# Row-max split moved after the transpose, softmax-sum folding rebalanced over DVE and Pool, and the row-sum matmuls divided over two macro steps

A Trainium2 kernel in raw Bass, reviewed for correctness before it was run.

## The reference

~~~python
import numpy as np
import jax
import jax.numpy as jnp
def _softmax(x, axis=-1):
    return jax.nn.softmax(x, axis=axis)
def _gelu(x):
    return jax.nn.gelu(x, approximate=True)
def _silu(x):
    return jax.nn.silu(x)
def _sigmoid(x):
    return jax.nn.sigmoid(x)
def _layernorm(x, axis=-1, eps=1e-05):
    m = jnp.mean(x, axis=axis, keepdims=True)
    v = jnp.var(x, axis=axis, keepdims=True)
    return (x - m) / jnp.sqrt(v + eps)
def _scatter_add(tgt, idx, src, axis=0):
    return tgt.at[idx].add(src)
def _segment_sum(src, seg, n):
    return jax.ops.segment_sum(src, seg, n)
kernel_name = 'mk_xattn_seq_d1_seqx_r2_7c8501'
def setup_inputs(seed: int=0):
    np.random.seed(seed)
    _w = jnp.asarray
    def _rec_inputs():
        import jax
        import jax.numpy as jnp
        _rk = jax.random.key(seed)
        x = -0.0002928 + 1 * jax.random.normal(jax.random.fold_in(_rk, 1), (8, 512, 1024), jnp.float32)
        _lenS = 512 - jax.random.randint(jax.random.fold_in(_rk, 7), (8,), 0, max(1, 512 // 4) + 1, jnp.int32)
        _lenS2 = 512 - jax.random.randint(jax.random.fold_in(_rk, 8), (8,), 0, max(1, 512 // 4) + 1, jnp.int32)
        _ctx_2048P = jax.random.normal(jax.random.fold_in(_rk, 12), (8, 16, 1024), jnp.float32)
        _ctx_2048c = jax.random.dirichlet(jax.random.fold_in(_rk, 512), 0.3 * jnp.ones((16,), jnp.float32), (8, 512))
        _ctx_2048t = jnp.einsum('bsk,bkd->bsd', _ctx_2048c, _ctx_2048P)
        _ctx_2048t = _ctx_2048t * jax.lax.rsqrt(jnp.mean(jnp.square(_ctx_2048t)) + 1e-12) * 0.953939
        ctx_2048 = -1.39393e-06 + 0.999914 * (_ctx_2048t + 0.3 * jax.random.normal(jax.random.fold_in(_rk, 612), (8, 512, 1024), jnp.float32))
        _validS = jnp.arange(512)[None, :] < _lenS[:, None]
        _validS2 = jnp.arange(512)[None, :] < _lenS2[:, None]
        _causal = jnp.tril(jnp.ones((512, 512), dtype=bool))
        mask_Bx1x2048_bf1 = jnp.ones((8, 1, 1024), dtype=bool)
        return (x, ctx_2048, mask_Bx1x2048_bf1)
    x, ctx_2048, mask_Bx1x2048_bf1 = _rec_inputs()
    def _L0_xattn_setup():
        import jax, jax.numpy as jnp
        import numpy as np
        import math
        N_HEADS = 16
        EPS = 1e-05
        def _masked_instance_norm(x, mask):
            m = mask.astype(x.dtype)
            x = x * m
            n_valid = jnp.sum(m, axis=-1, keepdims=True)
            mean = jnp.sum(x, axis=-1, keepdims=True) / n_valid
            var = jnp.sum(x * x, axis=-1, keepdims=True) / n_valid - mean * mean
            x = (x - mean) / jnp.sqrt(jax.nn.relu(var) + EPS)
            return x * m
        key = jax.random.key(seed)
        ks = jax.random.split(key, 8)
        bs, c, t1, t2 = (2, 512, 1024, 1024)
        s = 1.0 / math.sqrt(c)
        return {'x': jax.random.normal(ks[0], (bs, c, t1), jnp.float32), 'mask': jnp.ones((bs, 1, t1), jnp.bool_), 'kv': jax.random.normal(ks[1], (bs, c, t2), jnp.float32), 'kv_mask': jnp.ones((bs, 1, t2), jnp.bool_), 'Wq': jax.random.normal(ks[2], (c, c), jnp.float32) * s, 'bq': jnp.zeros((c,), jnp.float32), 'Wk': jax.random.normal(ks[3], (c, c), jnp.float32) * s, 'bk': jnp.zeros((c,), jnp.float32), 'Wv': jax.random.normal(ks[4], (c, c), jnp.float32) * s, 'bv': jnp.zeros((c,), jnp.float32)}
    _L0_xattn_all = _L0_xattn_setup()
    _L0_xattn_in = {k: v for k, v in _L0_xattn_all.items() if k in ('Wq', 'bq', 'Wk', 'bk', 'Wv', 'bv')}
    del _L0_xattn_all
    return {'x': x, 'ctx_2048': ctx_2048, 'mask_Bx1x2048_bf1': mask_Bx1x2048_bf1, 'L0_xattn_Wq': _L0_xattn_in['Wq'], 'L0_xattn_bq': _L0_xattn_in['bq'], 'L0_xattn_Wk': _L0_xattn_in['Wk'], 'L0_xattn_bk': _L0_xattn_in['bk'], 'L0_xattn_Wv': _L0_xattn_in['Wv'], 'L0_xattn_bv': _L0_xattn_in['bv']}
def reference(x, ctx_2048, mask_Bx1x2048_bf1, L0_xattn_Wq, L0_xattn_bq, L0_xattn_Wk, L0_xattn_bk, L0_xattn_Wv, L0_xattn_bv):
    import jax
    import jax.numpy as jnp
    def _L0_xattn_ref(x, mask, kv, kv_mask, Wq, bq, Wk, bk, Wv, bv):
        import jax, jax.numpy as jnp
        import numpy as np
        import math
        N_HEADS = 16
        EPS = 1e-05
        def _masked_instance_norm(x, mask):
            m = mask.astype(x.dtype)
            x = x * m
            n_valid = jnp.sum(m, axis=-1, keepdims=True)
            mean = jnp.sum(x, axis=-1, keepdims=True) / n_valid
            var = jnp.sum(x * x, axis=-1, keepdims=True) / n_valid - mean * mean
            x = (x - mean) / jnp.sqrt(jax.nn.relu(var) + EPS)
            return x * m
        bs, c, t1 = x.shape
        h = N_HEADS
        d = c // h
        scale = 1.0 / math.sqrt(d)
        q = jnp.einsum('oc,bct->bot', Wq, x) + bq[None, :, None]
        k = jnp.einsum('oc,bct->bot', Wk, kv) + bk[None, :, None]
        v = jnp.einsum('oc,bct->bot', Wv, kv) + bv[None, :, None]
        q = q.reshape(bs, h, d, t1).transpose(0, 1, 3, 2)
        k = k.reshape(bs, h, d, -1)
        v = v.reshape(bs, h, d, -1).transpose(0, 1, 3, 2)
        attn = jnp.einsum('bhqd,bhdk->bhqk', q * scale, k)
        attn = jnp.where(kv_mask[:, :, None, :], attn, -jnp.inf)
        attn = jax.nn.softmax(attn, axis=-1)
        mean = jnp.einsum('bhqk,bhkd->bhqd', attn, v)
        ex2 = jnp.einsum('bhqk,bhkd->bhqd', attn, v * v)
        std = jnp.sqrt(jax.nn.relu(ex2 - mean * mean))
        mean = mean.transpose(0, 1, 3, 2).reshape(bs, c, t1)
        std = std.transpose(0, 1, 3, 2).reshape(bs, c, t1)
        xn = _masked_instance_norm(x, mask)
        out = (xn * std + mean) * mask.astype(x.dtype)
        return out
    x = _L0_xattn_ref(x, mask_Bx1x2048_bf1, ctx_2048, mask_Bx1x2048_bf1, L0_xattn_Wq, L0_xattn_bq, L0_xattn_Wk, L0_xattn_bk, L0_xattn_Wv, L0_xattn_bv)
    return x
_drawn_inputs = setup_inputs
def setup_inputs(seed=0):
    import zlib
    import numpy as np
    out = dict(_drawn_inputs(seed))
    spreads = {'L0_xattn_bq': (0.0, 0.281), 'L0_xattn_bk': (0.0, 0.8), 'L0_xattn_bv': (0.0, 0.1)}
    factors = {}
    for name, (base, spread) in spreads.items():
        noise = np.random.default_rng([zlib.crc32(name.encode()), seed]).standard_normal(out[name].shape)
        drawn = base * np.exp(spread * noise) if base else spread * noise
        out[name] = jnp.asarray(drawn.astype(out[name].dtype))
    for name, factor in factors.items():
        out[name] = (out[name] * factor).astype(out[name].dtype)
    return out
~~~

## The kernel before

This version passed the check below.

Parts that the change does not touch are left out, as marked.

~~~python
from contextlib import ExitStack
import concourse.bass as bass
from concourse import mybir
F32 = mybir.dt.float32
F32R = mybir.dt.float32r
U8 = mybir.dt.uint8
ALU = mybir.AluOpType
ACT = mybir.ActivationFunctionType
AX_X = mybir.AxisListType.X
P = 128
EPS = 1e-5
MASKED = 2.0 ** 127
def wait(eng, sem, value):
    if isinstance(value, int) and value <= 0:
        return
    eng.wait_ge(sem, value)
def settled_wait(eng, sem, value):
    wait(eng, sem, value)
    if not isinstance(value, int):
        eng.nop(nofuse=True)
class Maxima:
    HD = 32
    GH = P // HD
    QH = 512
    MASK_ROW, MAX_ROW, ROWS = 3 * HD, 3 * HD + 1, 3 * HD + 3
    MACROS = 8
    def __init__(self, nc, ctx, T, scratch):
        GH = self.GH
        self.KT = T // P
        self.scratch = scratch
        def sb(name, shape, dt):
            return ctx.enter_context(nc.sbuf_tensor(name, shape, dt))
        def psum(name, shape):
            return ctx.enter_context(nc.psum_tensor(name, shape, F32))
        def sem(name):
            return ctx.enter_context(nc.semaphore(name))
        self.q_sb = sb("q_sb", [P, GH, T], F32R)
        self.k_sb = sb("k_sb", [P, GH, T], F32R)
        self.negmax2 = sb("negmax2", [P, 2, 2, self.KT], F32)
        self.negmax = sb("negmax", [P, self.KT], F32)
        self.negmax_parts = sb("negmax_parts", [P, 2 * self.KT], F32)
        self.negmax_rows = sb("negmax_rows", [2 * self.KT, P], F32R)
        self.ones = sb("ones", [P, self.HD], F32)
        self.ident = sb("ident", [P, P], F32)
        self.qk_max = psum("qk_max", [P, T])
        self.pv = psum("pv", [P, 2, self.QH])
        self.ones_done = sem("ones_done")
        self.ident_in = sem("ident_in")
        self.qk_in = [sem(f"qk_in{i}") for i in range(GH)]
        self.maxrow_in = [sem(f"maxrow_in{i}") for i in range(GH)]
        self.max_ready = sem("max_ready")
        self.max_taken = sem("max_taken")
        self.negmax_done = sem("negmax_done")
        self.parts_hi = sem("parts_hi")
        self.parts_done = sem("parts_done")
        self.turned = sem("turned")
        self.rows_done = sem("rows_done")
        self.score_ready = sem("score_ready")
        self.pv_taken = sem("pv_taken")
    def constants(self, pool):
        pool.memset(self.q_sb[self.MASK_ROW:self.ROWS, :, :].bitcast(F32), 1.0).then_inc(self.ones_done, 1)
        pool.wait_ge(self.ones_done, 1)
        pool.memset(self.k_sb[self.MASK_ROW:self.ROWS, :, :].bitcast(F32), 1.0).then_inc(self.ones_done, 1)
        pool.wait_ge(self.ones_done, 2)
        pool.memset(self.ones[:, :], 1.0).then_inc(self.ones_done, 1)
    def load_qk(self, sp, g, j):
        GH, HD = self.GH, self.HD
        q_hi, q_lo, k_hi, k_lo, v_t, mask_f, mask_b = self.scratch
        gg, s = g + j // GH, j % GH
        rows = bass.ds(gg * P + s * HD, HD)
        wait(sp, self.score_ready, self.MACROS * (4 * g + j - GH + 1))
        for part, (q_src, k_src) in enumerate(((q_hi, k_hi), (q_hi, k_lo), (q_lo, k_hi))):
            at = slice(part * HD, (part + 1) * HD)
            sp.dma_start(self.q_sb[at, s, :].bitcast(F32), q_src[rows, :]).then_inc(self.qk_in[s], 16)
            sp.dma_start(self.k_sb[at, s, :].bitcast(F32), k_src[rows, :]).then_inc(self.qk_in[s], 16)
        sp.dma_start(self.k_sb[self.MASK_ROW:self.MASK_ROW + 1, s, :].bitcast(F32),
                     mask_b[bass.ds(gg, 1), :]).then_inc(self.qk_in[s], 16)
    def load_maxrow(self, sp, g, j):
        s = j % self.GH
        sp.wait_ge(self.rows_done, 4 * g + j + 1)
        for n in range(2):
            sp.dma_start(self.q_sb[self.MAX_ROW + n:self.MAX_ROW + n + 1, s, :].bitcast(F32).rearrange(
                             "a (t q) -> a t q", q=P),
                         self.negmax_rows[n * self.KT:(n + 1) * self.KT, :].bitcast(F32)
                         ).then_inc(self.maxrow_in[s], 16)
    def max_tile(self, pe, g, j, n, half):
        s = j % self.GH
        if n == 0 and half == 0:
            pe.wait_ge(self.qk_in[s], 7 * 16 * (g + j // self.GH + 1))
        wait(pe, self.max_taken, 2 * self.KT * (4 * g + j) + 2 * n + half - 1)
        cols = slice(half * self.QH, (half + 1) * self.QH)
        pe.matmul(self.qk_max[:, cols], self.q_sb[0:self.MAX_ROW, s, n * P:(n + 1) * P],
                  self.k_sb[0:self.MAX_ROW, s, cols], start=True, stop=True).then_inc(self.max_ready, 1)
    def turn(self, pe, g, j):
        pe.wait_ge(self.parts_done, 4 * g + j + 1)
        wait(pe, self.pv_taken, 2 * (4 * g + j - 1))
        pe.transpose(self.pv[0:2 * self.KT, 1, 0:P], self.negmax_parts[:, :], self.ident[:, :]
                     ).then_inc(self.turned, 1)
    def take_max(self, dve, g, j, n, half):
        head = 4 * g + j
        dve.wait_ge(self.max_ready, 2 * self.KT * head + 2 * n + half + 1)
        if n == 0 and half == 0:
            wait(dve, self.negmax_done, head - 1)
        dve.tensor_reduce(self.negmax2[:, j % 2, half, n:n + 1], self.qk_max[:, half * self.QH:(half + 1) * self.QH],
                          AX_X, ALU.max, negate=True).then_inc(self.max_taken, 1)
    def split_max(self, dve, g, j, step):
        head, KT = 4 * g + j, self.KT
        if step == 0:
            settled_wait(dve, self.max_taken, 2 * KT * (head + 1))
            wait(dve, self.parts_done, head)
            dve.tensor_tensor(self.negmax[:, :], self.negmax2[:, j % 2, 0, :], self.negmax2[:, j % 2, 1, :],
                              ALU.min).then_inc(self.negmax_done, 1)
        elif step == 1:
            dve.wait_ge(self.negmax_done, head + 1)
            wait(dve, self.turned, head)
            dve.tensor_copy(self.negmax_parts[:, 0:KT].bitcast(F32R), self.negmax[:, :]).then_inc(self.parts_hi, 1)
        else:
            dve.wait_ge(self.parts_hi, head + 1)
            dve.tensor_tensor(self.negmax_parts[:, KT:2 * KT].bitcast(F32R), self.negmax[:, :],
                              self.negmax_parts[:, 0:KT], ALU.subtract).then_inc(self.parts_done, 1)
    def take_rows(self, dve, g, j):
        head = 4 * g + j
        dve.wait_ge(self.turned, head + 1)
        if j:
            dve.wait_ge(self.maxrow_in[j - 1], 32 * (g + 1))
        dve.tensor_copy(self.negmax_rows[:, :], self.pv[0:2 * self.KT, 1, 0:P]).then_inc(self.rows_done, 1)
def project(nc, x, kv, mask, wqT, bq, wkT, bk, wvT, bv, ident_in, scratch, norm_ab, mx):
    B, C, T = x.shape
    CT = C // P
    TT = T // P
    HALF = 512
    NH = T // HALF
    HD = 32
    HEADS = C // HD
    BANKS = 4
    TILES = CT * NH
    TPB = 2 * TILES + TT
    MAX0, SPLIT0, TURN0, ROWS0, MAX1 = 2, 10, 11, 12, 12
    assert TPB % BANKS == 0 and CT == 4 and NH == 2
    q_hi, q_lo, k_hi, k_lo, v_t, mask_f, mask_b = scratch
    with ExitStack() as ctx:
        def sb(name, shape, dt):
            return ctx.enter_context(nc.sbuf_tensor(name, shape, dt))
        def sem(name):
            return ctx.enter_context(nc.semaphore(name))
        w_hi = sb("w_hi", [P, 3, CT, C], F32R)
        w_lo = sb("w_lo", [P, 3, CT, C], F32R)
# ... lines 148 to 151 left out
        out_lo = sb("out_lo", [P, 2, T], F32R)
        v_sb = sb("v_sb", [P, HEADS, TT, HD], F32)
        xm = sb("xm", [P, T], F32)
        mask_u8 = sb("mask_u8", [P, T], U8)
# ... lines 156 to 159 left out
        sq4 = sb("sq4", [P, CT], F32)
        sums = sb("sums", [P, B * CT], F32)
        sqs = sb("sqs", [P, B * CT], F32)
        nval = sb("nval", [P, B], F32)
# ... lines 164 to 171 left out
        ps = [ctx.enter_context(nc.psum_tensor(f"proj{i}", [P, HALF], F32)) for i in range(BANKS)]
# ... lines 173 to 201 left out
        def _(sp):
# ... lines 203 to 207 left out
            def load_kv(b, r):
                settled_wait(sp, lo_done, 8 * b + 1 + r)
                sp.wait_ge(xm_done, 4 * b + 1 + r)
                sp.dma_start(raw[:, r, :], channels(kv, b, r)).then_inc(raw_in[r], 16)
# ... lines 212 to 215 left out
            def load_mask(b):
                settled_wait(sp, mask_done, b)
                row = mask[b] if isinstance(b, int) else mask[bass.ds(b, 1)].rearrange("a o t -> (a o) t")
                sp.dma_start(mask_u8[:, :], row.broadcast_to([P, T])).then_inc(mask_in, 16)
# ... lines 220 to 225 left out
            def store(b, n, o):
# ... lines 227 to 230 left out
                sp.dma_start(lo[rows, :], out_lo[:, o % 2, :].bitcast(F32)).then_inc(stored[o % 2], 16)
            def store_v(b, part):
                sp.wait_ge(evac_done, TPB * b + 2 * TILES + (part + 1) * TT // 2)
                tiles = slice(part * TT // 2, (part + 1) * TT // 2)
                for g in range(CT):
# ... lines 236 to 246 left out
            load_w(2, wvT)
            sp.dma_start(mx.ident[:, :], ident_in).then_inc(mx.ident_in, 16)
            def body(b, first=False, last=False):
                if last:
# ... lines 251 to 284 left out
        @block.gpsimd
        def _(pool):
            mx.constants(pool)
        @block.scalar
# ... lines 289 to 338 left out
        def _(dve):
            def weight_lo(j):
                dve.wait_ge(w_hi_done, j + 1)
                dve.tensor_tensor(w_lo[:, j, :, :], w_raw[j], w_hi[:, j, :, :].bitcast(F32),
                                  ALU.subtract).then_inc(w_lo_done, 1)
            def take_mask(b):
                settled_wait(dve, mask_in, 16 * b + 16)
                settled_wait(dve, mask_stored, 32 * CT * b)
                wait(dve, xm_done, 4 * b)
                dve.tensor_copy(mask_sb[:, :], mask_u8[:, :]).then_inc(mask_done, 1)
                dve.wait_ge(mask_done, b + 1)
                dve.tensor_scalar(mask_row, mask_sb[mx.MASK_ROW:mx.MASK_ROW + 1, :], MASKED, -MASKED, ALU.mult,
                                  ALU.add).then_inc(maskrow_done, 1)
                dve.tensor_reduce(nval[:, bass.ds(b, 1)], mask_sb[:, :], AX_X, ALU.add).then_inc(nval_done, 1)
            def part_lo(b, first, r):
                dve.wait_ge(hi_done, 8 * b + first + r + 1)
                wait(dve, mm_done, TPB * b - TPB + TILES if first == 0 else TPB * b)
                dve.tensor_tensor(in_lo[:, first + r, :], raw[:, r, :], in_hi[:, first + r, :].bitcast(F32),
                                  ALU.subtract).then_inc(lo_done, 1)
            def times_mask(b, r):
                settled_wait(dve, sq_done, 4 * b + r)
                if r == 0:
                    wait(dve, stat_done, 2 * b)
                wait(dve, mask_done, b + 1)
                dve.tensor_tensor_reduce(xm[:, :], raw[:, r, :], mask_sb[:, :], 1.0, 0.0, ALU.mult,
                                         ALU.add, sum4[:, r:r + 1]).then_inc(xm_done, 1)
            def keep_sums(b):
                dve.wait_ge(xm_done, 4 * b + 4)
                dve.tensor_copy(sums[:, bass.ds(b * CT, CT)], sum4[:, :]).then_inc(stat_done, 1)
                settled_wait(dve, sq_done, 4 * b + 4)
                dve.tensor_copy(sqs[:, bass.ds(b * CT, CT)], sq4[:, :]).then_inc(stat_done, 1)
            def evacuate_lo(b, n, i):
# ... lines 371 to 376 left out
                dve.scalar_tensor_tensor(out_lo[:, o % 2, cols], ps[t % BANKS][:, :], bqk[:, n, o:o + 1],
                                         out_hi[:, o % 2, cols].bitcast(F32), ALU.add,
                                         ALU.subtract).then_inc(evac_done, 1)
            def evacuate_v(b, i):
                t = 2 * TILES + i
                settled_wait(dve, mm_done, TPB * b + t + 1)
                wait(dve, v_stored, 32 * CT * b)
                dve.tensor_tensor(v_sb[:, :, i, :], ps[t % BANKS][:, :].rearrange("p (h d) -> p h d", d=HD),
                                  bv_sb[:, :].rearrange("p (h d) -> p h d", d=HD),
                                  ALU.add).then_inc(evac_done, 1)
            def norm():
                dve.wait_ge(stat_done, 2 * B)
# ... lines 389 to 392 left out
                def grouped(t):
                    return t[:, :].rearrange("p (b c) -> p b c", c=CT)
                dve.tensor_tensor(grouped(mean), grouped(sums), by_batch, ALU.mult).then_inc(chain, 1)
                dve.tensor_tensor(grouped(var), grouped(sqs), by_batch, ALU.mult).then_inc(chain, 1)
                dve.wait_ge(chain, 3)
                dve.tensor_tensor(mean2[:, :], mean[:, :], mean[:, :], ALU.mult).then_inc(chain, 1)
                dve.wait_ge(chain, 4)
                dve.tensor_tensor(sqs[:, :], var[:, :], mean2[:, :], ALU.subtract).then_inc(root, 1)
                dve.wait_ge(root, 1)
                dve.tensor_scalar(var[:, :], sqs[:, :], 0.0, EPS, ALU.max, ALU.add).then_inc(chain, 1)
                dve.wait_ge(root, 2)
                dve.reciprocal(norm_ab[:, 0, :], mean2[:, :]).then_inc(chain, 1)
                dve.wait_ge(chain, 6)
                dve.scalar_tensor_tensor(norm_ab[:, 1, :], mean[:, :], -1.0, norm_ab[:, 0, :], ALU.mult,
                                         ALU.mult).then_inc(chain, 1)
                dve.wait_ge(chain, 7)
            def first_heads(t):
                if MAX0 <= t < MAX0 + mx.KT:
                    for half in range(2):
                        mx.take_max(dve, 0, 0, t - MAX0, half)
                if t == SPLIT0:
                    for step in range(3):
                        mx.split_max(dve, 0, 0, step)
                if t == ROWS0:
                    mx.take_rows(dve, 0, 0)
                if MAX1 <= t < MAX1 + mx.KT:
                    for half in range(2):
                        mx.take_max(dve, 0, 1, t - MAX1, half)
            weight_lo(0)
            for r in range(CT):
                part_lo(0, 0, r)
            dve.wait_ge(consts_in, 48)
            dve.wait_ge(mx.ones_done, 3)
            take_mask(0)
            def body(b, first=False, last=False):
                for i in range(TILES):
# ... lines 429 to 433 left out
                    if first and i >= CT:
                        part_lo(0, 4, i - CT)
                    if not first and i < CT:
                        part_lo(b, 4, i)
                    if last:
# ... lines 439 to 463 left out
        def _(pe):
            def products(b, t, pairs):
                wait(pe, evac_done, TPB * b + t - BANKS + 1)
                for n, (lhsT, rhs) in enumerate(pairs):
                    mm = pe.matmul(ps[t % BANKS][:, :], lhsT, rhs, start=(n == 0), stop=(n == len(pairs) - 1))
                mm.then_inc(mm_done, 1)
            def parts(a_hi, a_lo, b_hi, b_lo):
                return [(a_hi, b_hi), (a_hi, b_lo), (a_lo, b_hi)]
# ... lines 472 to 481 left out
            def body(b, first=False, last=False):
# ... lines 483 to 498 left out
                for i in range(TT):
                    rows = slice(i * P, (i + 1) * P)
                    pairs = []
                    for c in range(CT):
# ... lines 503 to 508 left out
def attend(nc, x, out, scratch, sum_rows, recip_rows, norm_ab, mx):
    B, C, T = x.shape
    HD, GH, QH, MACROS, ROWS = mx.HD, mx.GH, mx.QH, mx.MACROS, mx.ROWS
    NG = B * C // P
    KT = T // P
    SCALE = float(HD) ** -0.5
    assert GH == 4 and KT == 8 and T == 2 * QH
    q_hi, q_lo, k_hi, k_lo, v_t, mask_f, mask_b = scratch
    x_rows = x.rearrange("b c t -> (b c) t")
    out_rows = out.rearrange("b c t -> (b c) t")
    with ExitStack() as ctx:
        def sb(name, shape, dt):
            return ctx.enter_context(nc.sbuf_tensor(name, shape, dt))
        def psum(name, shape):
            return ctx.enter_context(nc.psum_tensor(name, shape, F32))
        def sem(name):
            return ctx.enter_context(nc.semaphore(name))
        v_sb = sb("v_sb_", [P, GH, KT * HD], F32)
        vv_sb = sb("vv_sb", [P, GH, KT, 2 * HD], F32)
        probs = sb("probs", [P, 4, KT, QH], F32)
        added = sb("added", [P, 2, GH, 2, QH], F32)
        pv_sb = sb("pv_sb", [P, 2, T], F32)
        mean_a = sb("mean_a", [P, T], F32)
        mean_b = sb("mean_b", [P, T], F32)
        sq_a = sb("sq_a", [P, T], F32)
        sq_b = sb("sq_b", [P, T], F32)
        mean_raw = sb("mean_raw", [P, T], F32)
        sq_raw = sb("sq_raw", [P, T], F32)
        mean = sb("mean_", [P, T], F32)
# ... lines 538 to 540 left out
        recip = sb("recip", [P, T], F32)
        sum_sb = sb("sum_sb", [P, T], F32)
        sum_c = sb("sum_c", [P, GH, T // P], F32)
        recip_c = sb("recip_c", [P, GH, T // P], F32)
        recip_m = sb("recip_m", [P, GH, T // P], F32)
        mask_c = sb("mask_c", [P, T // P], F32)
        ab = sb("ab", [P, 2], F32)
        score = psum("score", [P, 2, 2 * QH])
        q_sb, k_sb, qk_max, pv, ones = mx.q_sb, mx.k_sb, mx.qk_max, mx.pv, mx.ones
        max_taken, score_ready, pv_taken, maxrow_in = mx.max_taken, mx.score_ready, mx.pv_taken, mx.maxrow_in
        v_in = [sem(f"v_in{i}") for i in range(GH)]
        probs_ready = sem("probs_ready")
        vsq_ready = sem("vsq_ready")
        pv_done = sem("pv_done")
        first_added = sem("first_added")
        last_added = sem("last_added")
        all_added = sem("all_added")
# ... lines 558 to 580 left out
        LAST = NG - 1
# ... lines 582 to 587 left out
        def is_last(g):
            return isinstance(g, int) and g == LAST
        def exists(f):
            return not isinstance(f, int) or f >= 0
        def has_head(g, j):
            return not (is_last(g) and j >= GH)
        @block.sync
        def _(sp):
# ... lines 596 to 600 left out
            def regroup(g, j):
                jj = j % GH
                settled_wait(sp, pv_taken, 2 * (4 * g + j + 1))
                if jj == 0:
                    wait(sp, folded, 2 * (g + j // GH))
# ... lines 606 to 608 left out
            def sums_to_queries(f):
                sp.wait_ge(sums_taken, 2 * f + 2)
                sp.dma_start(sum_rows[bass.ds(f * GH, GH), :], sum_sb[0:P:HD, :]).then_inc(sums_stored, 16)
                sp.wait_ge(sums_stored, 16 * (f + 1))
                wait(sp, recipm_done, f)
                sp.dma_start(sum_c[:, :, :], sum_rows[bass.ds(f * GH, GH), :].rearrange(
# ... lines 615 to 617 left out
            def recip_to_channels(f):
                sp.wait_ge(recipm_done, f + 1)
                sp.dma_start(recip_rows[bass.ds(f * GH, GH), :].rearrange("h (p e) -> p h e", p=P),
                             recip_m[:, :, :]).then_inc(recip_stored, 16)
                settled_wait(sp, recip_stored, 16 * (f + 1))
                wait(sp, scaled, 2 * f)
                for h in range(GH):
# ... lines 625 to 661 left out
        def _(pe):
            def scores(g, j, m):
                if m == 0:
                    pe.wait_ge(maxrow_in[j], 32 * (g + 1))
                wait(pe, probs_ready, MACROS * (4 * g + j) + m - 1)
                for n in range(2):
                    kt = 2 * (m % 4) + n
                    mm = pe.matmul(score[:, m % 2, n * QH:(n + 1) * QH], k_sb[0:ROWS, j, kt * P:(kt + 1) * P],
                                   q_sb[0:ROWS, j, (m // 4) * QH:(m // 4 + 1) * QH], start=True, stop=True)
                mm.then_inc(score_ready, 1)
            def products(g, j, m):
                head, half = 4 * g + j, m // 4
                pe.wait_ge(probs_ready, MACROS * head + m + 1)
                if m == 0:
                    pe.wait_ge(vsq_ready, 2 * (head + 1))
                if m % 4 == 0:
                    wait(pe, pv_taken, 2 * head + half - 1)
                if m == 4 and has_head(g, j + 1):
                    pe.wait_ge(mx.rows_done, head + 2)
                for n in range(2):
                    kt = 2 * (m % 4) + n
                    mm = pe.matmul(pv[64 * n:64 * n + 64, half, :], vv_sb[:, j, kt, :],
                                   probs[:, (2 * j + half) % 4, kt, :], start=(m % 4 == 0), stop=(m % 4 == 3))
                mm.then_inc(pv_done, 1)
            def sums(f, maxima):
                pe.wait_ge(totalled, 8 * f + 8)
                for half in range(2):
                    pe.wait_ge(max_taken, maxima - 1 + half)
                    for h in range(GH):
                        mm = pe.matmul(qk_max[h * HD:(h + 1) * HD, half * QH:(half + 1) * QH], ones[:, :],
                                       added[:, half, h, 0, :], start=True, stop=True)
                    mm.then_inc(sums_ready, 1)
            def body(g):
                for j in range(GH):
                    for m in range(MACROS):
                        scores(g, j, m)
                        with_sums = j == 0 and m == 4 and exists(g - 1)
                        if with_sums:
                            sums(g - 1, 2 * KT * (4 * g + 2) + 2 * m)
                            pe.wait_ge(sums_taken, 2 * g - 1)
                        if has_head(g, j + 2):
                            mx.max_tile(pe, g, j + 2, m, 0)
                        if m:
                            products(g, j, m - 1)
                        elif j:
                            products(g, j - 1, MACROS - 1)
                        elif exists(g - 1):
                            products(g - 1, GH - 1, MACROS - 1)
                        if m == 2 and has_head(g, j + 1):
                            mx.turn(pe, g, j + 1)
                        if with_sums:
                            pe.wait_ge(sums_taken, 2 * g)
                        if has_head(g, j + 2):
                            mx.max_tile(pe, g, j + 2, m, 1)
            over_groups(pe, body)
            products(LAST, GH - 1, MACROS - 1)
            sums(LAST, 2 * KT * (4 * LAST + 4))
        @block.scalar
        def _(act):
            def square_v(g, j):
                s = j % GH
                act.wait_ge(v_in[s], 16 * (g + j // GH + 1))
                wait(act, pv_done, MACROS * (4 * g + j - GH + 1))
                v = v_sb[:, s, :].rearrange("p (k d) -> p k d", d=HD)
                act.activation(vv_sb[:, s, :, 0:HD], v, ACT.Copy).then_inc(vsq_ready, 1)
                act.activation(vv_sb[:, s, :, HD:2 * HD], v, ACT.Square).then_inc(vsq_ready, 1)
            def exp(g, j, m):
                head, half = 4 * g + j, m // 4
                unit = 2 * head + half
                act.wait_ge(score_ready, MACROS * head + m + 1)
                if m % 4 == 0:
                    wait(act, all_added, unit - 3)
                kt = 2 * (m % 4)
                act.activation(probs[:, (2 * j + half) % 4, kt:kt + 2, :].rearrange("p k q -> p (k q)"),
                               score[:, m % 2, :], ACT.Exp, scale=SCALE).then_inc(probs_ready, 1)
            def take_pv(g, j, half):
                head = 4 * g + j
                act.wait_ge(pv_done, MACROS * head + 4 * half + 4)
                if half == 0:
                    wait(act, regrouped[j % 2], 64 * (2 * g + j // 2))
                act.activation(pv_sb[:, j % 2, half * QH:(half + 1) * QH], pv[:, half, :],
                               ACT.Copy).then_inc(pv_taken, 1)
            def mean_squared(f):
# ... lines 745 to 759 left out
            def body(g):
                for j in range(GH):
                    for m in range(MACROS):
                        exp(g, j, m)
                        if m == 1 and j:
                            take_pv(g, j - 1, 1)
                        if m == 1 and not j and exists(g - 1):
                            take_pv(g - 1, GH - 1, 1)
                        if m == 5:
                            take_pv(g, j, 0)
                        if m == 6 and has_head(g, j + 1):
                            square_v(g, j + 1)
                        if j == 0 and m == 4 and exists(g - 2):
                            root(g - 2)
                        if j == 3 and m == 2 and exists(g - 1):
                            mean_squared(g - 1)
                        if j == 3 and m == 4 and exists(g - 1):
                            normalise(g - 1)
                        if j == 0 and m == 1 and exists(g - 2):
                            relu(g - 2)
            over_groups(act, body)
# ... lines 781 to 783 left out
            mean_squared(LAST)
            normalise(LAST)
            relu(LAST)
            root(LAST)
        @block.vector
        def _(dve):
            def add_first(g, j, half, n):
                unit = 8 * g + 2 * j + half
                dve.wait_ge(pv_done, 4 * unit + 2)
                exps = probs[:, (2 * j + half) % 4, :, :]
                dve.tensor_tensor(exps[:, n, :], exps[:, n, :], exps[:, 2 + n, :], ALU.add).then_inc(first_added, 1)
            def take_sums(f):
                for half in range(2):
                    cols = slice(half * QH, (half + 1) * QH)
                    dve.wait_ge(sums_ready, 2 * f + half + 1)
                    wait(dve, sums_stored, 16 * f)
                    dve.tensor_copy(sum_sb[:, cols], qk_max[:, cols]).then_inc(sums_taken, 1)
            def invert(f):
                settled_wait(dve, sums_in, 32 * (f + 1))
                wait(dve, recipm_done, f)
                dve.reciprocal(recip_c[:, :, :], sum_c[:, :, :]).then_inc(recip_done, 1)
                settled_wait(dve, recip_done, f + 1)
                wait(dve, recip_stored, 16 * f)
                dve.tensor_tensor(recip_m[:, :, :], recip_c[:, :, :],
                                  mask_c[:, :].rearrange("p (a e) -> p a e", a=1).broadcast_to([P, GH, T // P]),
                                  ALU.mult).then_inc(recipm_done, 1)
# ... lines 810 to 813 left out
            def variance(f, half):
                cols = slice(half * QH, (half + 1) * QH)
                dve.wait_ge(meansq_done, f + 1)
                dve.tensor_tensor(sq[:, cols], sq[:, cols], std[:, cols], ALU.subtract).then_inc(var_done, 1)
            def times_std(f, half):
                cols = slice(half * QH, (half + 1) * QH)
                dve.wait_ge(std_done, f + 1)
                dve.wait_ge(xn_done, f + 1)
                dve.tensor_tensor(x_sb[:, cols], x_sb[:, cols], std[:, cols], ALU.mult).then_inc(prod_done, 1)
            def plus_mean(f, half):
                cols = slice(half * QH, (half + 1) * QH)
                dve.wait_ge(prod_done, 2 * f + half + 1)
                dve.tensor_tensor(x_sb[:, cols], x_sb[:, cols], mean[:, cols], ALU.add).then_inc(out_done, 1)
            def body(g):
                for j in range(GH):
                    for m in range(MACROS):
                        if j == 0 and m == 4 and exists(g - 1):
                            take_sums(g - 1)
                        for half in range(2):
                            if has_head(g, j + 1) and 2 * m + half < 3:
                                mx.split_max(dve, g, j + 1, 2 * m + half)
                            if has_head(g, j + 2):
                                mx.take_max(dve, g, j + 2, m, half)
                        if m == 2 and has_head(g, j + 1):
                            mx.take_rows(dve, g, j + 1)
                        if m == 3 or m == 4:
                            add_first(g, j, 0, m - 3)
                        if m == 7:
                            add_first(g, j, 1, 0)
                        if m == 0 and (j or exists(g - 1)):
                            add_first(g if j else g - 1, (j - 1) % GH, 1, 1)
                        if j == 0 and m in (5, 6) and exists(g - 2):
                            times_std(g - 2, m - 5)
                        if j == 1 and m in (1, 2) and exists(g - 2):
                            plus_mean(g - 2, m - 1)
                        if j == 1 and m == 5 and exists(g - 1):
                            invert(g - 1)
                            take_ab(g - 1)
                        if j == 3 and m in (5, 6) and exists(g - 1):
                            variance(g - 1, m - 5)
            over_groups(dve, body)
            add_first(LAST, GH - 1, 1, 1)
            for half in range(2):
                times_std(LAST - 1, half)
            for half in range(2):
                plus_mean(LAST - 1, half)
            take_sums(LAST)
            invert(LAST)
            take_ab(LAST)
            for half in range(2):
                variance(LAST, half)
            for half in range(2):
                times_std(LAST, half)
                plus_mean(LAST, half)
        @block.gpsimd
        def _(pool):
            def add_last(g, j, half):
                unit = 8 * g + 2 * j + half
                pool.wait_ge(pv_done, 4 * unit + 4)
                exps = probs[:, (2 * j + half) % 4, :, :].rearrange("p k q -> p (k q)")
                pool.tensor_tensor(exps[:, 4 * QH:6 * QH], exps[:, 4 * QH:6 * QH], exps[:, 6 * QH:8 * QH],
                                   ALU.add).then_inc(last_added, 1)
                pool.wait_ge(last_added, unit + 1)
                pool.wait_ge(first_added, 2 * unit + 2)
                if j == 0:
                    wait(pool, sums_ready, 2 * g)
                pool.tensor_tensor(added[:, half, j, :, :].rearrange("p k q -> p (k q)"), exps[:, 0:2 * QH],
                                   exps[:, 4 * QH:6 * QH], ALU.add).then_inc(all_added, 1)
                pool.wait_ge(all_added, unit + 1)
                pool.tensor_tensor(added[:, half, j, 0, :], added[:, half, j, 0, :], added[:, half, j, 1, :],
                                   ALU.add).then_inc(totalled, 1)
            def fold(f):
                for s in regrouped:
                    pool.wait_ge(s, 128 * (f + 1))
                wait(pool, scaled, 2 * f)
                pool.tensor_tensor(mean_raw[:, :], mean_a[:, :], mean_b[:, :], ALU.add).then_inc(folded, 1)
                pool.tensor_tensor(sq_raw[:, :], sq_a[:, :], sq_b[:, :], ALU.add).then_inc(folded, 1)
            def divide(f):
                pool.wait_ge(recip_in, 64 * (f + 1))
                pool.wait_ge(folded, 2 * (f + 1))
                wait(pool, out_done, 2 * f)
                pool.tensor_tensor(mean[:, :], mean_raw[:, :], recip[:, :], ALU.mult).then_inc(scaled, 1)
                pool.tensor_tensor(sq[:, :], sq_raw[:, :], recip[:, :], ALU.mult).then_inc(scaled, 1)
            def body(g):
                for j in range(GH):
                    if j:
                        add_last(g, j - 1, 1)
                    elif exists(g - 1):
                        add_last(g - 1, GH - 1, 1)
                    add_last(g, j, 0)
                    if j == 0 and exists(g - 1):
                        fold(g - 1)
                    if j == 2 and exists(g - 1):
                        divide(g - 1)
            over_groups(pool, body)
            add_last(LAST, GH - 1, 1)
            fold(LAST)
            divide(LAST)
def cross_attention(nc, x, kv, mask, wqT, bq, wkT, bk, wvT, bv, ident_in, out):
    B, C, T = x.shape
    groups = B * C // P
    def dram(name, shape):
        return nc.dram_tensor(name, shape, F32, kind="Internal").ap()
# ... lines 917 to 920 left out
    with ExitStack() as ctx:
        norm_ab = ctx.enter_context(nc.sbuf_tensor("norm_ab", [P, 2, groups], F32))
# ... lines 923 to 925 left out
def kernel(x, ctx_2048, mask_Bx1x2048_bf1, L0_xattn_Wq, L0_xattn_bq, L0_xattn_Wk, L0_xattn_bk, L0_xattn_Wv,
# ... lines 927 to 943 left out
    args = [nc.dram_tensor(n, a.shape, mybir.dt.from_np(a.dtype), kind="ExternalInput").ap()
            for n, a in arrays.items()]
    out = nc.dram_tensor("out", arrays["x"].shape, F32, kind="ExternalOutput").ap()
# ... lines 947 to 949 left out
~~~

## The change

The change rearranges the Vector engine's work per head. The two halves of the negated row maximum are joined by one reduce, transposed once in fp32, and split into high and low float32r rows while leaving PSUM. The exponentials are folded with a three-plane reduce into a spare ninth plane of `probs`, with Pool adding the remaining planes. The row-sum matmuls that borrow `qk_max` are issued one half at macro 4 and the other at macro 5, so the maxima pipeline stalls less.

~~~diff
--- before.py
+++ after.py
@@ -37,10 +37,9 @@
         self.q_sb = sb("q_sb", [P, GH, T], F32R)
         self.k_sb = sb("k_sb", [P, GH, T], F32R)
         self.negmax2 = sb("negmax2", [P, 2, 2, self.KT], F32)
         self.negmax = sb("negmax", [P, self.KT], F32)
-        self.negmax_parts = sb("negmax_parts", [P, 2 * self.KT], F32)
-        self.negmax_rows = sb("negmax_rows", [2 * self.KT, P], F32R)
+        self.negmax_rows = sb("negmax_rows", [self.KT, 2, P], F32R)
         self.ones = sb("ones", [P, self.HD], F32)
         self.ident = sb("ident", [P, P], F32)
         self.qk_max = psum("qk_max", [P, T])
         self.pv = psum("pv", [P, 2, self.QH])
@@ -50,11 +49,10 @@
         self.maxrow_in = [sem(f"maxrow_in{i}") for i in range(GH)]
         self.max_ready = sem("max_ready")
         self.max_taken = sem("max_taken")
         self.negmax_done = sem("negmax_done")
-        self.parts_hi = sem("parts_hi")
-        self.parts_done = sem("parts_done")
         self.turned = sem("turned")
+        self.rows_hi = sem("rows_hi")
         self.rows_done = sem("rows_done")
         self.score_ready = sem("score_ready")
         self.pv_taken = sem("pv_taken")
     def constants(self, pool):
@@ -80,9 +78,9 @@
         sp.wait_ge(self.rows_done, 4 * g + j + 1)
         for n in range(2):
             sp.dma_start(self.q_sb[self.MAX_ROW + n:self.MAX_ROW + n + 1, s, :].bitcast(F32).rearrange(
                              "a (t q) -> a t q", q=P),
-                         self.negmax_rows[n * self.KT:(n + 1) * self.KT, :].bitcast(F32)
+                         self.negmax_rows[:, n, :].bitcast(F32)
                          ).then_inc(self.maxrow_in[s], 16)
     def max_tile(self, pe, g, j, n, half):
         s = j % self.GH
         if n == 0 and half == 0:
@@ -91,40 +89,36 @@
         cols = slice(half * self.QH, (half + 1) * self.QH)
         pe.matmul(self.qk_max[:, cols], self.q_sb[0:self.MAX_ROW, s, n * P:(n + 1) * P],
                   self.k_sb[0:self.MAX_ROW, s, cols], start=True, stop=True).then_inc(self.max_ready, 1)
     def turn(self, pe, g, j):
-        pe.wait_ge(self.parts_done, 4 * g + j + 1)
+        pe.wait_ge(self.negmax_done, 4 * g + j + 1)
         wait(pe, self.pv_taken, 2 * (4 * g + j - 1))
-        pe.transpose(self.pv[0:2 * self.KT, 1, 0:P], self.negmax_parts[:, :], self.ident[:, :]
-                     ).then_inc(self.turned, 1)
+        pe.transpose(self.pv[0:self.KT, 1, 0:P], self.negmax[:, :], self.ident[:, :]).then_inc(self.turned, 1)
     def take_max(self, dve, g, j, n, half):
         head = 4 * g + j
         dve.wait_ge(self.max_ready, 2 * self.KT * head + 2 * n + half + 1)
         if n == 0 and half == 0:
             wait(dve, self.negmax_done, head - 1)
         dve.tensor_reduce(self.negmax2[:, j % 2, half, n:n + 1], self.qk_max[:, half * self.QH:(half + 1) * self.QH],
                           AX_X, ALU.max, negate=True).then_inc(self.max_taken, 1)
-    def split_max(self, dve, g, j, step):
-        head, KT = 4 * g + j, self.KT
-        if step == 0:
-            settled_wait(dve, self.max_taken, 2 * KT * (head + 1))
-            wait(dve, self.parts_done, head)
-            dve.tensor_tensor(self.negmax[:, :], self.negmax2[:, j % 2, 0, :], self.negmax2[:, j % 2, 1, :],
-                              ALU.min).then_inc(self.negmax_done, 1)
-        elif step == 1:
-            dve.wait_ge(self.negmax_done, head + 1)
-            wait(dve, self.turned, head)
-            dve.tensor_copy(self.negmax_parts[:, 0:KT].bitcast(F32R), self.negmax[:, :]).then_inc(self.parts_hi, 1)
+    def join_max(self, dve, g, j):
+        head = 4 * g + j
+        settled_wait(dve, self.max_taken, 2 * self.KT * (head + 1))
+        wait(dve, self.turned, head)
+        dve.tensor_reduce(self.negmax[:, :], self.negmax2[:, j % 2, :, :].rearrange("p h n -> p n h"), AX_X,
+                          ALU.min).then_inc(self.negmax_done, 1)
+    def take_rows(self, dve, g, j, part):
+        head = 4 * g + j
+        turned = self.pv[0:self.KT, 1, 0:P]
+        if part == 0:
+            dve.wait_ge(self.turned, head + 1)
+            if j:
+                dve.wait_ge(self.maxrow_in[j - 1], 32 * (g + 1))
+            dve.tensor_copy(self.negmax_rows[:, 0, :], turned).then_inc(self.rows_hi, 1)
         else:
-            dve.wait_ge(self.parts_hi, head + 1)
-            dve.tensor_tensor(self.negmax_parts[:, KT:2 * KT].bitcast(F32R), self.negmax[:, :],
-                              self.negmax_parts[:, 0:KT], ALU.subtract).then_inc(self.parts_done, 1)
-    def take_rows(self, dve, g, j):
-        head = 4 * g + j
-        dve.wait_ge(self.turned, head + 1)
-        if j:
-            dve.wait_ge(self.maxrow_in[j - 1], 32 * (g + 1))
-        dve.tensor_copy(self.negmax_rows[:, :], self.pv[0:2 * self.KT, 1, 0:P]).then_inc(self.rows_done, 1)
+            dve.wait_ge(self.rows_hi, head + 1)
+            dve.tensor_tensor(self.negmax_rows[:, 1, :], turned, self.negmax_rows[:, 0, :].bitcast(F32),
+                              ALU.subtract).then_inc(self.rows_done, 1)
 def project(nc, x, kv, mask, wqT, bq, wkT, bk, wvT, bv, ident_in, scratch, norm_ab, mx):
     B, C, T = x.shape
     CT = C // P
     TT = T // P
@@ -134,9 +128,9 @@
     HEADS = C // HD
     BANKS = 4
     TILES = CT * NH
     TPB = 2 * TILES + TT
-    MAX0, SPLIT0, TURN0, ROWS0, MAX1 = 2, 10, 11, 12, 12
+    MAX0, JOIN0, TURN0, ROWS0, MAX1 = 2, 10, 11, 12, 12
     assert TPB % BANKS == 0 and CT == 4 and NH == 2
     q_hi, q_lo, k_hi, k_lo, v_t, mask_f, mask_b = scratch
     with ExitStack() as ctx:
         def sb(name, shape, dt):
@@ -409,13 +403,13 @@
             def first_heads(t):
                 if MAX0 <= t < MAX0 + mx.KT:
                     for half in range(2):
                         mx.take_max(dve, 0, 0, t - MAX0, half)
-                if t == SPLIT0:
-                    for step in range(3):
-                        mx.split_max(dve, 0, 0, step)
+                if t == JOIN0:
+                    mx.join_max(dve, 0, 0)
                 if t == ROWS0:
-                    mx.take_rows(dve, 0, 0)
+                    for part in range(2):
+                        mx.take_rows(dve, 0, 0, part)
                 if MAX1 <= t < MAX1 + mx.KT:
                     for half in range(2):
                         mx.take_max(dve, 0, 1, t - MAX1, half)
             weight_lo(0)
@@ -524,9 +518,9 @@
         def sem(name):
             return ctx.enter_context(nc.semaphore(name))
         v_sb = sb("v_sb_", [P, GH, KT * HD], F32)
         vv_sb = sb("vv_sb", [P, GH, KT, 2 * HD], F32)
-        probs = sb("probs", [P, 4, KT, QH], F32)
+        probs = sb("probs", [P, 4, KT + 1, QH], F32)
         added = sb("added", [P, 2, GH, 2, QH], F32)
         pv_sb = sb("pv_sb", [P, 2, T], F32)
         mean_a = sb("mean_a", [P, T], F32)
         mean_b = sb("mean_b", [P, T], F32)
@@ -682,26 +676,25 @@
                     kt = 2 * (m % 4) + n
                     mm = pe.matmul(pv[64 * n:64 * n + 64, half, :], vv_sb[:, j, kt, :],
                                    probs[:, (2 * j + half) % 4, kt, :], start=(m % 4 == 0), stop=(m % 4 == 3))
                 mm.then_inc(pv_done, 1)
-            def sums(f, maxima):
-                pe.wait_ge(totalled, 8 * f + 8)
-                for half in range(2):
-                    pe.wait_ge(max_taken, maxima - 1 + half)
-                    for h in range(GH):
-                        mm = pe.matmul(qk_max[h * HD:(h + 1) * HD, half * QH:(half + 1) * QH], ones[:, :],
-                                       added[:, half, h, 0, :], start=True, stop=True)
-                    mm.then_inc(sums_ready, 1)
+            def sums(f, half, maxima):
+                if half == 0:
+                    pe.wait_ge(totalled, 8 * f + 8)
+                pe.wait_ge(max_taken, maxima)
+                for h in range(GH):
+                    mm = pe.matmul(qk_max[h * HD:(h + 1) * HD, half * QH:(half + 1) * QH], ones[:, :],
+                                   added[:, half, h, 0, :], start=True, stop=True)
+                mm.then_inc(sums_ready, 1)
             def body(g):
                 for j in range(GH):
                     for m in range(MACROS):
                         scores(g, j, m)
-                        with_sums = j == 0 and m == 4 and exists(g - 1)
+                        with_sums = j == 0 and m in (4, 5) and exists(g - 1)
+                        if has_head(g, j + 2) and not (with_sums and m == 4):
+                            mx.max_tile(pe, g, j + 2, m, 0)
                         if with_sums:
-                            sums(g - 1, 2 * KT * (4 * g + 2) + 2 * m)
-                            pe.wait_ge(sums_taken, 2 * g - 1)
-                        if has_head(g, j + 2):
-                            mx.max_tile(pe, g, j + 2, m, 0)
+                            sums(g - 1, m - 4, 2 * KT * (4 * g + 2) + 2 * m - 1)
                         if m:
                             products(g, j, m - 1)
                         elif j:
                             products(g, j - 1, MACROS - 1)
@@ -709,14 +702,17 @@
                             products(g - 1, GH - 1, MACROS - 1)
                         if m == 2 and has_head(g, j + 1):
                             mx.turn(pe, g, j + 1)
                         if with_sums:
-                            pe.wait_ge(sums_taken, 2 * g)
+                            pe.wait_ge(sums_taken, 2 * g - 1 + m - 4)
+                        if has_head(g, j + 2) and with_sums and m == 4:
+                            mx.max_tile(pe, g, j + 2, m, 0)
                         if has_head(g, j + 2):
                             mx.max_tile(pe, g, j + 2, m, 1)
             over_groups(pe, body)
             products(LAST, GH - 1, MACROS - 1)
-            sums(LAST, 2 * KT * (4 * LAST + 4))
+            for half in range(2):
+                sums(LAST, half, 2 * KT * (4 * LAST + 4))
         @block.scalar
         def _(act):
             def square_v(g, j):
                 s = j % GH
@@ -789,16 +785,16 @@
         def _(dve):
             def add_first(g, j, half, n):
                 unit = 8 * g + 2 * j + half
                 dve.wait_ge(pv_done, 4 * unit + 2)
-                exps = probs[:, (2 * j + half) % 4, :, :]
-                dve.tensor_tensor(exps[:, n, :], exps[:, n, :], exps[:, 2 + n, :], ALU.add).then_inc(first_added, 1)
-            def take_sums(f):
-                for half in range(2):
-                    cols = slice(half * QH, (half + 1) * QH)
-                    dve.wait_ge(sums_ready, 2 * f + half + 1)
-                    wait(dve, sums_stored, 16 * f)
-                    dve.tensor_copy(sum_sb[:, cols], qk_max[:, cols]).then_inc(sums_taken, 1)
+                exps = probs[:, (2 * j + half) % 4, :, n * QH // 2:(n + 1) * QH // 2]
+                dve.tensor_reduce(exps[:, KT, :], exps[:, 0:3, :].rearrange("p k q -> p q k"), AX_X,
+                                  ALU.add).then_inc(first_added, 1)
+            def take_sums(f, half):
+                cols = slice(half * QH, (half + 1) * QH)
+                dve.wait_ge(sums_ready, 2 * f + half + 1)
+                wait(dve, sums_stored, 16 * f)
+                dve.tensor_copy(sum_sb[:, cols], qk_max[:, cols]).then_inc(sums_taken, 1)
             def invert(f):
                 settled_wait(dve, sums_in, 32 * (f + 1))
                 wait(dve, recipm_done, f)
                 dve.reciprocal(recip_c[:, :, :], sum_c[:, :, :]).then_inc(recip_done, 1)
@@ -826,17 +822,17 @@
                 dve.tensor_tensor(x_sb[:, cols], x_sb[:, cols], mean[:, cols], ALU.add).then_inc(out_done, 1)
             def body(g):
                 for j in range(GH):
                     for m in range(MACROS):
-                        if j == 0 and m == 4 and exists(g - 1):
-                            take_sums(g - 1)
                         for half in range(2):
-                            if has_head(g, j + 1) and 2 * m + half < 3:
-                                mx.split_max(dve, g, j + 1, 2 * m + half)
+                            if j == 0 and (m, half) in ((4, 0), (5, 1)) and exists(g - 1):
+                                take_sums(g - 1, half)
+                            if has_head(g, j + 1) and m == 0 and half == 1:
+                                mx.join_max(dve, g, j + 1)
                             if has_head(g, j + 2):
                                 mx.take_max(dve, g, j + 2, m, half)
-                        if m == 2 and has_head(g, j + 1):
-                            mx.take_rows(dve, g, j + 1)
+                            if has_head(g, j + 1) and m == 2:
+                                mx.take_rows(dve, g, j + 1, half)
                         if m == 3 or m == 4:
                             add_first(g, j, 0, m - 3)
                         if m == 7:
                             add_first(g, j, 1, 0)
@@ -856,9 +852,10 @@
             for half in range(2):
                 times_std(LAST - 1, half)
             for half in range(2):
                 plus_mean(LAST - 1, half)
-            take_sums(LAST)
+            for half in range(2):
+                take_sums(LAST, half)
             invert(LAST)
             take_ab(LAST)
             for half in range(2):
                 variance(LAST, half)
@@ -869,17 +866,16 @@
         def _(pool):
             def add_last(g, j, half):
                 unit = 8 * g + 2 * j + half
                 pool.wait_ge(pv_done, 4 * unit + 4)
-                exps = probs[:, (2 * j + half) % 4, :, :].rearrange("p k q -> p (k q)")
-                pool.tensor_tensor(exps[:, 4 * QH:6 * QH], exps[:, 4 * QH:6 * QH], exps[:, 6 * QH:8 * QH],
-                                   ALU.add).then_inc(last_added, 1)
+                exps = probs[:, (2 * j + half) % 4, :, :]
+                pool.tensor_tensor(exps[:, 3:5, :], exps[:, 3:5, :], exps[:, 5:7, :], ALU.add).then_inc(last_added, 1)
                 pool.wait_ge(last_added, unit + 1)
                 pool.wait_ge(first_added, 2 * unit + 2)
                 if j == 0:
                     wait(pool, sums_ready, 2 * g)
-                pool.tensor_tensor(added[:, half, j, :, :].rearrange("p k q -> p (k q)"), exps[:, 0:2 * QH],
-                                   exps[:, 4 * QH:6 * QH], ALU.add).then_inc(all_added, 1)
+                pool.tensor_tensor(added[:, half, j, :, :], exps[:, 3:5, :], exps[:, KT - 1:KT + 1, :],
+                                   ALU.add).then_inc(all_added, 1)
                 pool.wait_ge(all_added, unit + 1)
                 pool.tensor_tensor(added[:, half, j, 0, :], added[:, half, j, 0, :], added[:, half, j, 1, :],
                                    ALU.add).then_inc(totalled, 1)
             def fold(f):
~~~

## The check

The check is the build for the chip, then a run in the instruction-level simulator with its race detector on. The run must end, and the outputs must be finite and agree with the reference within bounds. The ways it can end:

A. it passes
B. a data race: two accesses to the same memory (SBUF, PSUM or DRAM) that nothing orders, a PSUM bank conflict among them
C. a semaphore race: a wait that different increments can meet, or an increment or clear that is not ordered with a wait and can change what the wait sees
D. deadlock or hang: instructions wait on each other for ever, whether the build finds the cycle, the simulator stops, or the run times out
E. NaN or inf turns up in an output or on the way
F. wrong values: finite, but they differ from the reference by more than the check allows
G. a read of memory that was never written or still holds another tile's data, or an access out of bounds
H. the build refuses the kernel: no space, an operand or instruction that the hardware rules do not allow, or a check of the builder such as low-precision accumulation
I. the chip stops the program with an error

## The review, before the run

**`qk_max`, shared by max tiles and row sums (least trusted).** PE writes it in `max_tile` and `sums`; DVE reads it in `take_max` and `take_sums`. Half 0 and half 1 are separate 2 KiB banks.

Let h = 4g+2, the head whose tiles run during j = 0, and number tile (n, half) as i = 2n+half. `max_taken` equals 16h+i+1 once tile i has been read. `max_tile` waits for 16h+i-1, which means tile i-2, the previous user of that bank, has been read.

- m = 4: `sums(g-1, 0, …)` waits for 16h+2·4-1 = 16h+7. Tiles 0..6 are read, and tile 6 = (3,0) is the last user of bank 0. Safe. The delayed `max_tile(4,0)` follows the `sums_taken >= 2g-1` wait. Safe.
- m = 5: `sums(g-1, 1, …)` waits for 16h+2·5-1 = 16h+9, so tiles 0..8 are read. Bank 1's last user is tile 9 = (4,1), which PE issued at the end of m = 4. Its read raises the count to 16h+10, and nothing waits for that before these sums.

Other edges that could order tile 9's read before the half-1 sums:
- `scores(g,0,5)` waits on `probs_ready`, an ACT count that does not depend on this DVE read.
- `max_tile(5,0)` waits for the same 16h+9.
- The `totalled` wait applies only to half 0.
- The `sums_taken >= 2g` wait comes after the matmuls.

The DVE reads tile 9 immediately after tile 8, the read that releases PE. The overlap is therefore also likely in time: PE writes four 32-partition blocks of bank 1 while `tensor_reduce` reads it. The old code used `maxima - 1 + half` with both halves at m = 4, giving 7 and 8, which was right. The new bound lacks the extra one for half 1. The first occurrence is g = 1. The closing calls wait for all tiles, 2·KT·(4·LAST+4), and are safe.

**`negmax`.** DVE writes it in `join_max` and PE reads it in `turn` after `negmax_done >= head+1`. Reuse is held by `wait(dve, self.turned, head)`. Safe.

**`negmax2`.** Join now follows `take_max(j+2, 0, 0)`, which writes the other parity. The `negmax_done >= head-1` wait still covers reuse. The join's `max_taken` wait may be overshot by one, but only by later increments from the same in-order engine.

**`negmax_rows` and pv bank 1.** Part 1 waits for `rows_hi`, and only part 1 raises `rows_done`. That gates both the DMA and the `products` write at m = 4, so both DVE reads of pv finish first. Part 0's `maxrow_in[j-1] >= 32*(g+1)` covers both row DMAs. The subtraction has one PSUM input, which is legal.

**`probs`.** DVE sums planes 0–2 into plane 8, one column half per call. Pool adds 5,6 into 3,4, then adds planes 7,8. Every plane is counted once. Pool's writes to 3,4 wait for `pv_done 4*unit+4`, and DVE's reads are disjoint from them. Reuse of plane 8 is ordered through `all_added`, exp, `probs_ready` and `pv_done`. Both halves are written before Pool reads plane 8.

**Counts and progress.** `first_added` still rises by two per unit and `sums_ready` / `sums_taken` by two per group. DVE's positions (4,0) and (5,1) match PE's order, so no wait cycle appears.

**Space.** `probs` grows by 8 KiB. The attend stage comes to about 206.5 KiB if the three hidden lines are [P, T] tiles. The Trainium skill's SBUF page gives about 208 KiB usable. Tight, but it fits.

**Numerics.** Any small change in the max cancels in the softmax, and the hi/lo split keeps the same precision. The strided `tensor_reduce` shapes match their outputs.

Chances: A 4%, B 86%, C 2%, D 1%, E 1%, F 2%, G 1%, H 3%, I 0%.

Forecast: B

## The result

The version failed with a data race.

~~~text
PsumBankConflict: PSUM bank conflict (core 0): PE WRITE(qk_max) and the earlier DVE READ(qk_max) both use PSUM bank 1, partitions 0-31, and nothing orders them: the earlier instruction is DVE instruction #513 and engine PE is only synchronized with DVE instructions through #512. Two engines may not access one 2048-byte PSUM bank within the same 32-partition quadrant at the same time, reads included and whether or not their bytes overlap (here partitions 0-127 on DVE and 0-31 on PE): the bank is one single-ported RAM per partition and the hardware does not arbitrate. On trn2 the NEFF runs to completion and NRT reports TRAINIUM_NC_ERROR_TYPE_PSUM_COLLISION (NRT_EXEC_COMPLETED_WITH_ERR, code 1004), a colliding read can return corrupted data and a colliding Activation or DVE write is mostly dropped; measured for every pairing of a PE write, an Activation read or write and a DVE read or write in one block, clean across quadrants and across banks. Order the two with a semaphore wait, or put them on different banks. (neuron-cc's scheduler fences such pairs, in a pass concourse does not run; Tile serializes the accesses to each PSUM bank.)
Prior Instruction I-5949 : DVE TensorReduce wait:S[max_ready]>=106 out=[dt.float32@negmax2_set+12:[[32, 128], [1, 1]]] in=[dt.float32@qk_max_set+512:[[1024, 128], [1, 512]]] op=AluOpType.max axis=AxisListType.X negate=True  update:S[max_taken]++1
Current Instruction I-3366 :  PE Matmult wait:S[max_taken]>=105 out=[dt.float32@qk_max_set+512:[[1024, 32], [1, 512]]] in=[dt.float32@added_set+4096:[[8192, 128], [1, 512]], dt.float32@ones_set:[[32, 128], [1, 32]]] start_tensor_calc=True stop_tensor_calc=True tile_size=(128, 32) tile_position=(0, 0) 
~~~

## The repair

A later version passed the same check. Against the failing version:

~~~diff
--- before.py
+++ after.py
@@ -687,19 +687,19 @@
                 mm.then_inc(sums_ready, 1)
             def body(g):
                 for j in range(GH):
                     for m in range(MACROS):
                         scores(g, j, m)
                         with_sums = j == 0 and m in (4, 5) and exists(g - 1)
                         if has_head(g, j + 2) and not (with_sums and m == 4):
                             mx.max_tile(pe, g, j + 2, m, 0)
                         if with_sums:
-                            sums(g - 1, m - 4, 2 * KT * (4 * g + 2) + 2 * m - 1)
+                            sums(g - 1, m - 4, 2 * KT * (4 * g + 2) + 2 * m - 1 + m - 4)
                         if m:
                             products(g, j, m - 1)
                         elif j:
                             products(g, j - 1, MACROS - 1)
                         elif exists(g - 1):
                             products(g - 1, GH - 1, MACROS - 1)
                         if m == 2 and has_head(g, j + 1):
                             mx.turn(pe, g, j + 1)
                         if with_sums:
~~~

## Why

**The fault.** The row sums borrow `qk_max` from the max tiles, one half per 2 KiB PSUM bank. Before PE writes a half, DVE must have finished reading the last max tile in that half. After the change the bound that `sums` sets on those reads is `pe.wait_ge(max_taken, maxima)`, with this call:

`sums(g - 1, m - 4, 2 * KT * (4 * g + 2) + 2 * m - 1)`

The old `sums` waited for `maxima - 1 + half`, with both halves issued at m = 4. The change moved half 1 to m = 5 and folded the `- 1` into the caller. The `+ half` was dropped.

**The arithmetic.** Let h = 4g+2, and number a head's tiles i = 2n + half. DVE raises `max_taken` to 16h + i + 1 when it has read tile i.

- Half 0 at m = 4: the bound is 16h + 7, so tiles 0 to 6 are read. Tile 6 is the last one in bank 0. This is right.
- Half 1 at m = 5: the bound is 16h + 9, so tiles 0 to 8 are read. PE issued tile 9, (n, half) = (4, 1), at the end of m = 4. It sits in bank 1, and its read is only counted at 16h + 10.

**The message.** The earlier instruction waits for `max_ready` >= 106, which is 16·6 + 10. Its output `negmax2_set+12` is parity 0, half 1, n = 4. So it is `take_max` of tile 9 of head 6, the head whose max tiles run at g = 1, j = 0.

The PE matmul waits for `max_taken` >= 105, which is 16·6 + 9. Its operand `added_set+4096` is half 1, head 0 of the group. It is the first of the four half-1 sum matmuls.

The tool says PE is synchronized only through DVE instruction #512. In the DVE body the read of tile 8 comes directly before that of tile 9, and 105 is the count it produces. The read of tile 9 is #513, so nothing orders it before the write.

No other PE wait in between helps. `max_tile` for (5, 0) asks for the same 16h + 9. `scores` waits on ACT's `probs_ready`. The `sums_taken` wait at m = 5 comes after the sum matmuls.

**The repair.** It changes one expression: the bound becomes `2 * m - 1 + m - 4` above the head's base. At m = 4 the added term is 0 and the bound stays 16h + 7. At m = 5 it is 1 and the bound becomes 16h + 10, or 106 at g = 1. That is the count DVE reaches when it has read tile 9.

This cures the fault, because PE now waits for the very read that conflicted.

It adds no wait cycle. PE issues tile 9 at the end of m = 4, before this wait. In DVE's code the read of tile 9 comes before `take_sums` of half 1, which is at (5, 1).

The repair touches nothing else. The move of the max split after the transpose, the three-plane reduce into the ninth plane of `probs`, the new Pool planes and the other halves of the `sums` split stay as they were, and that version passed. The closing `sums` calls wait for every tile of the last head and needed no change.

**What is not settled.** The failing run stopped at this pair, so it does not show whether output values would have been wrong there.

## On a chip

Yes, it can do harm if the two accesses overlap in time, which the code allows because the read that releases PE directly precedes the conflicting read. The PSUM page of the Trainium skill says that two engines on one bank and quadrant at once raise an error, that the run still goes to its end and completes with status 1004, and that the colliding read mostly returns wrong data. The two also use the same bytes, so by the code alone a late read could take row sums for scores.

## The review in hindsight

The review was right. The deciding step numbered the tiles by bank and compared each bound with the last user of the bank about to be written: "m = 5: `sums(g-1, 1, …)` waits for 16h+2·5-1 = 16h+9, so tiles 0..8 are read. Bank 1's last user is tile 9".

It then went through the other PE waits that might have ordered the read and dismissed each one. It also compared with the old `maxima - 1 + half` and named the missing one for half 1. It gave g = 1 as the first occurrence, and the message's 106 and 105 fit that exactly.

The places it marked safe, including the tight SBUF estimate and the `probs` planes, were unchanged in the version that passed.

## What to carry to other kernels

When a wait on a running count is moved to another loop step or its offset is folded into the caller, recompute it for every call with real numbers: name the last user of the bank about to be written, and the count its access raises. Do this for each alternating bank separately, because a bound that is right for the even bank can be one short for the odd one. A reader on another engine must be counted as finished before PE writes that bank within a 32-partition quadrant that the reader uses. The previous item on the same engine being finished does not cover it.
